# Expert tile loop: row transposes and their high/low split moved one pair ahead, with three split buffers instead of two

A Trainium2 kernel in raw Bass, reviewed for correctness before it was run.

## The reference

~~~python
import numpy as np
import jax
import jax.numpy as jnp
def _softmax(x, axis=-1):
    return jax.nn.softmax(x, axis=axis)
def _gelu(x):
    return jax.nn.gelu(x, approximate=True)
def _silu(x):
    return jax.nn.silu(x)
def _sigmoid(x):
    return jax.nn.sigmoid(x)
def _layernorm(x, axis=-1, eps=1e-05):
    m = jnp.mean(x, axis=axis, keepdims=True)
    v = jnp.var(x, axis=axis, keepdims=True)
    return (x - m) / jnp.sqrt(v + eps)
def _scatter_add(tgt, idx, src, axis=0):
    return tgt.at[idx].add(src)
def _segment_sum(src, seg, n):
    return jax.ops.segment_sum(src, seg, n)
kernel_name = 'mk_xattn_ffn_d1_seqx_r4_7a5432'
def setup_inputs(seed: int=0):
    np.random.seed(seed)
    _w = jnp.asarray
    def _rec_inputs():
        import jax
        import jax.numpy as jnp
        _rk = jax.random.key(seed)
        x = -0.0003929 + 0.9999 * jax.random.normal(jax.random.fold_in(_rk, 1), (32, 112, 256), jnp.float32)
        _lenS = 112 - jax.random.randint(jax.random.fold_in(_rk, 7), (32,), 0, max(1, 112 // 4) + 1, jnp.int32)
        _lenS2 = 375 - jax.random.randint(jax.random.fold_in(_rk, 8), (32,), 0, max(1, 375 // 4) + 1, jnp.int32)
        _ctx_768P = jax.random.normal(jax.random.fold_in(_rk, 11), (32, 16, 192), jnp.float32)
        _ctx_768c = jax.random.dirichlet(jax.random.fold_in(_rk, 511), 0.3 * jnp.ones((16,), jnp.float32), (32, 375))
        _ctx_768t = jnp.einsum('bsk,bkd->bsd', _ctx_768c, _ctx_768P)
        _ctx_768t = _ctx_768t * jax.lax.rsqrt(jnp.mean(jnp.square(_ctx_768t)) + 1e-12) * 0.953939
        ctx_768 = -7.36909e-05 + 0.999899 * (_ctx_768t + 0.3 * jax.random.normal(jax.random.fold_in(_rk, 611), (32, 375, 192), jnp.float32))
        return (x, ctx_768)
    x, ctx_768 = _rec_inputs()
    def _L0_xattn_setup():
        import jax, jax.numpy as jnp
        import numpy as np
        EPS = 1e-05
        def layernorm(x, g, b):
            mu = jnp.mean(x, axis=-1, keepdims=True)
            var = jnp.mean(jnp.square(x - mu), axis=-1, keepdims=True)
            return (x - mu) * jax.lax.rsqrt(var + EPS) * g + b
        key = jax.random.key(seed)
        ks = jax.random.split(key, 12)
        B, L1, L2 = (8, 512, 512)
        D1, D2, E = (256, 192, 256)
        s1, s2, se = (D1 ** (-0.5), D2 ** (-0.5), E ** (-0.5))
        return {'modality1': jax.random.normal(ks[0], (B, L1, D1), jnp.float32), 'modality2': jax.random.normal(ks[1], (B, L2, D2), jnp.float32), 'ln1_g': jnp.ones((D1,), jnp.float32), 'ln1_b': jnp.zeros((D1,), jnp.float32), 'ln2_g': jnp.ones((D2,), jnp.float32), 'ln2_b': jnp.zeros((D2,), jnp.float32), 'Wq': jax.random.normal(ks[2], (D1, E), jnp.float32) * s1, 'bq': jax.random.normal(ks[3], (E,), jnp.float32) * 0.01, 'Wk': jax.random.normal(ks[4], (D2, E), jnp.float32) * s2, 'bk': jax.random.normal(ks[5], (E,), jnp.float32) * 0.01, 'Wv': jax.random.normal(ks[6], (D2, E), jnp.float32) * s2, 'bv': jax.random.normal(ks[7], (E,), jnp.float32) * 0.01, 'Wo': jax.random.normal(ks[8], (E, D1), jnp.float32) * se, 'bo': jax.random.normal(ks[9], (D1,), jnp.float32) * 0.01}
    _L0_xattn_all = _L0_xattn_setup()
    _L0_xattn_in = {k: v for k, v in _L0_xattn_all.items() if k in ('ln1_g', 'ln1_b', 'ln2_g', 'ln2_b', 'Wq', 'bq', 'Wk', 'bk', 'Wv', 'bv', 'Wo', 'bo')}
    del _L0_xattn_all
    def _L0_ffn_setup():
        import jax, jax.numpy as jnp
        import numpy as np
        H = 256
        I = 128
        E = 8
        K = 2
        SI = I * 2
        B, S = (2, 256)
        def _mlp(x, gw, uw, dw):
            return jax.nn.silu(x @ gw.T) * (x @ uw.T) @ dw.T
        key = jax.random.key(seed)
        ks = jax.random.split(key, 9)
        s = 0.02
        return {'x': jax.random.normal(ks[0], (B, S, H), jnp.float32), 'gate_w': jax.random.normal(ks[1], (E, H), jnp.float32) * s, 'lb_bias': jnp.zeros((E,), jnp.float32), 'expert_gate_w': jax.random.normal(ks[2], (E, I, H), jnp.float32) * s, 'expert_up_w': jax.random.normal(ks[3], (E, I, H), jnp.float32) * s, 'expert_down_w': jax.random.normal(ks[4], (E, H, I), jnp.float32) * s, 'shared_gate_w': jax.random.normal(ks[5], (SI, H), jnp.float32) * s, 'shared_up_w': jax.random.normal(ks[6], (SI, H), jnp.float32) * s, 'shared_down_w': jax.random.normal(ks[7], (H, SI), jnp.float32) * s}
    _L0_ffn_all = _L0_ffn_setup()
    _L0_ffn_in = {k: v for k, v in _L0_ffn_all.items() if k in ('gate_w', 'lb_bias', 'expert_gate_w', 'expert_up_w', 'expert_down_w', 'shared_gate_w', 'shared_up_w', 'shared_down_w')}
    del _L0_ffn_all
    return {'x': x, 'ctx_768': ctx_768, 'L0_xattn_ln1_g': _L0_xattn_in['ln1_g'], 'L0_xattn_ln1_b': _L0_xattn_in['ln1_b'], 'L0_xattn_ln2_g': _L0_xattn_in['ln2_g'], 'L0_xattn_ln2_b': _L0_xattn_in['ln2_b'], 'L0_xattn_Wq': _L0_xattn_in['Wq'], 'L0_xattn_bq': _L0_xattn_in['bq'], 'L0_xattn_Wk': _L0_xattn_in['Wk'], 'L0_xattn_bk': _L0_xattn_in['bk'], 'L0_xattn_Wv': _L0_xattn_in['Wv'], 'L0_xattn_bv': _L0_xattn_in['bv'], 'L0_xattn_Wo': _L0_xattn_in['Wo'], 'L0_xattn_bo': _L0_xattn_in['bo'], 'L0_ffn_gate_w': _L0_ffn_in['gate_w'], 'L0_ffn_lb_bias': _L0_ffn_in['lb_bias'], 'L0_ffn_expert_gate_w': _L0_ffn_in['expert_gate_w'], 'L0_ffn_expert_up_w': _L0_ffn_in['expert_up_w'], 'L0_ffn_expert_down_w': _L0_ffn_in['expert_down_w'], 'L0_ffn_shared_gate_w': _L0_ffn_in['shared_gate_w'], 'L0_ffn_shared_up_w': _L0_ffn_in['shared_up_w'], 'L0_ffn_shared_down_w': _L0_ffn_in['shared_down_w']}
def reference(x, ctx_768, L0_xattn_ln1_g, L0_xattn_ln1_b, L0_xattn_ln2_g, L0_xattn_ln2_b, L0_xattn_Wq, L0_xattn_bq, L0_xattn_Wk, L0_xattn_bk, L0_xattn_Wv, L0_xattn_bv, L0_xattn_Wo, L0_xattn_bo, L0_ffn_gate_w, L0_ffn_lb_bias, L0_ffn_expert_gate_w, L0_ffn_expert_up_w, L0_ffn_expert_down_w, L0_ffn_shared_gate_w, L0_ffn_shared_up_w, L0_ffn_shared_down_w):
    import jax
    import jax.numpy as jnp
    def _L0_xattn_ref(modality1, modality2, ln1_g, ln1_b, ln2_g, ln2_b, Wq, bq, Wk, bk, Wv, bv, Wo, bo):
        import jax, jax.numpy as jnp
        import numpy as np
        EPS = 1e-05
        def layernorm(x, g, b):
            mu = jnp.mean(x, axis=-1, keepdims=True)
            var = jnp.mean(jnp.square(x - mu), axis=-1, keepdims=True)
            return (x - mu) * jax.lax.rsqrt(var + EPS) * g + b
        E = Wq.shape[1]
        scaling = E ** (-0.5)
        x1 = layernorm(modality1, ln1_g, ln1_b)
        x2 = layernorm(modality2, ln2_g, ln2_b)
        q = x1 @ Wq + bq
        k = x2 @ Wk + bk
        v = x2 @ Wv + bv
        scores = jnp.einsum('bqe,bke->bqk', q, k) * scaling
        attn = jax.nn.softmax(scores, axis=-1)
        ctx = jnp.einsum('bqk,bke->bqe', attn, v)
        return ctx @ Wo + bo
    def _L0_ffn_ref(x, gate_w, lb_bias, expert_gate_w, expert_up_w, expert_down_w, shared_gate_w, shared_up_w, shared_down_w):
        import jax, jax.numpy as jnp
        import numpy as np
        H = 256
        I = 128
        E = 8
        K = 2
        SI = I * 2
        B, S = (2, 256)
        def _mlp(x, gw, uw, dw):
            return jax.nn.silu(x @ gw.T) * (x @ uw.T) @ dw.T
        b, s, h = x.shape
        xf = x.reshape(-1, h)
        logits = xf @ gate_w.T + lb_bias
        scores = jax.nn.sigmoid(logits.astype(jnp.float32))
        topw, topi = jax.lax.top_k(scores, K)
        topw = (topw / (topw.sum(-1, keepdims=True) + 1e-08)).astype(x.dtype)
        out = jnp.zeros_like(xf)
        for e in range(E):
            m = topi == e
            sel = m.any(axis=-1)
            cnt = m.sum()
            wmean = (topw * m).sum() / jnp.maximum(cnt, 1).astype(topw.dtype)
            y = _mlp(xf, expert_gate_w[e], expert_up_w[e], expert_down_w[e])
            out = out + jnp.where(sel[:, None], y * wmean, jnp.zeros((), x.dtype))
        out = out.reshape(b, s, h)
        out = out + _mlp(x, shared_gate_w, shared_up_w, shared_down_w)
        return out
    x = x + _L0_xattn_ref(_layernorm(x, axis=-1), ctx_768, L0_xattn_ln1_g, L0_xattn_ln1_b, L0_xattn_ln2_g, L0_xattn_ln2_b, L0_xattn_Wq, L0_xattn_bq, L0_xattn_Wk, L0_xattn_bk, L0_xattn_Wv, L0_xattn_bv, L0_xattn_Wo, L0_xattn_bo)
    x = x + _L0_ffn_ref(_layernorm(x, axis=-1), L0_ffn_gate_w, L0_ffn_lb_bias, L0_ffn_expert_gate_w, L0_ffn_expert_up_w, L0_ffn_expert_down_w, L0_ffn_shared_gate_w, L0_ffn_shared_up_w, L0_ffn_shared_down_w)
    return x
_drawn_inputs = setup_inputs
def setup_inputs(seed=0):
    import zlib
    import numpy as np
    out = dict(_drawn_inputs(seed))
    spreads = {'L0_xattn_ln1_g': (1.0, 0.2),
     'L0_xattn_ln1_b': (0.0, 0.428),
     'L0_xattn_ln2_g': (1.0, 0.2),
     'L0_xattn_ln2_b': (0.0, 0.1),
     'L0_ffn_lb_bias': (0.0, 0.8)}
    factors = {'L0_xattn_bq': 8.0,
     'L0_xattn_bk': 8.0,
     'L0_xattn_bv': 6.719,
     'L0_xattn_bo': 6.341,
     'L0_ffn_gate_w': 8.0,
     'L0_ffn_expert_gate_w': 7.834,
     'L0_ffn_expert_up_w': 7.705,
     'L0_ffn_expert_down_w': 7.742,
     'L0_ffn_shared_gate_w': 3.915,
     'L0_ffn_shared_up_w': 3.888,
     'L0_ffn_shared_down_w': 3.87}
    for name, (base, spread) in spreads.items():
        noise = np.random.default_rng([zlib.crc32(name.encode()), seed]).standard_normal(out[name].shape)
        drawn = base * np.exp(spread * noise) if base else spread * noise
        out[name] = jnp.asarray(drawn.astype(out[name].dtype))
    for name, factor in factors.items():
        out[name] = (out[name] * factor).astype(out[name].dtype)
    return out
~~~

## The kernel before

This version passed the check below.

Parts that the change does not touch are left out, as marked.

~~~python
from contextlib import ExitStack
import math
import concourse.bass as bass
from concourse import mybir
F32 = mybir.dt.float32
F32R = mybir.dt.float32r
BF16 = mybir.dt.bfloat16
I32 = mybir.dt.int32
ALU = mybir.AluOpType
ACT = mybir.ActivationFunctionType
AX = mybir.AxisListType
EPS = 1e-5
NOWHERE = float(2 ** 20)
ROUNDED = float(2 ** 30)
GROUP = 4
TILE = 128
def attention_and_experts(nc, x, ctx_in, wq_t, wq, wk_t, wk, wv_t, wv, wo, g2_rows, columns, b2_columns,
                          bo, gate_w_t, lb_rows, gate_up_t, down_t, region_rows, expert_ids, tile_ids, tile_starts,
                          token_ids, row_ids,
                          expert_rows, token_rows, out):
    B, T, D = x.shape
    K, DC = ctx_in.shape[1:]
    KT = 3
    KP = K // KT
    DT = D // 128
    FA = DC + 2
    FH = FA // 2
    E = lb_rows.shape[1]
    UNITS = down_t.shape[1]
    SHARED = UNITS - E
    BLOCK = GROUP * T
    NB = B // GROUP
    R = B * T
    NT = tile_ids.shape[1]
    NK = tile_starts.shape[1]
    SW = token_rows.shape[1]
    SCALE = float(D) ** -0.5
    CHUNKS = 8
    CHUNK = gate_up_t.shape[1] // CHUNKS
    RING = 16
    PAIRS = NT // 2
    MOST = (2 * R + E * (TILE - 1)) // TILE
    FIELD = 3
    QUAD = 4
    GATE_UP = DT * 2 * 128
    FIRST = 5
    INS = 5
    OUTS = 5
    DESTS = 8
    LOW_STEPS = 4
    WEIGHTS_IN = 30
    FROM, UPTO = 16512, 229344
    LAST = 44
# ... lines 54 to 59 left out
    with top:
# ... lines 61 to 72 left out
        def ps(name, shape):
            return top.enter_context(nc.psum_tensor(name, shape, F32))
        def sem(name):
            return top.enter_context(nc.semaphore(name))
# ... lines 77 to 79 left out
        def valid(b):
            return 0 <= b < B
        def pair(p):
            return 0 <= p < PAIRS
        X = sb("x_sb", [T, B, D])
        XNT = sb("xn_t_all", [128, DT, B * T])
        GUH = sb("gate_up_hi", [128, 2 * DT * UNITS, 128], F32R)
        GUL = sb("gate_up_lo", [128, 2 * DT * UNITS, 128], F32R)
        ROUTE = sb("route", [T, 2, B, E])
        ID = sb("identity", [128, 128])
        ER = sb("region_first", [128, E])
        BEFORE = sb("before", [128, E, E])
        TOKEN = sb("returned_row", [T, B])
        SLOT = sb("send_rows", [T, B, 2], I32)
        ONES = sb("ones", [T, 128])
        WARM = sb("warm_up", [T, 1])
        ONESB = sb("ones_bf", [T, T], BF16)
        TRIB = sb("earlier_bf", [T, T], BF16)
        STAGE_IDS = sb("stage_ids_sb", [128, NT])
        EI = sb("expert_ids_sb", [128, E])
        ROWI = sb("row_ids_sb", [128, 1])
        ROWB = sb("row_first", [T, 1])
        PLACE = sb("tile_place", [128, 1])
        EX = sb("exp_minus", [T, GROUP, E])
        EX1 = sb("one_plus_exp", [T, GROUP, E])
        SC = sb("route_scores", [T, GROUP, E])
        GT = sb("greater", [T, GROUP, E, E])
        GE = sb("greater_equal", [T, GROUP, E, E])
        AHEAD = sb("is_ahead", [T, GROUP, E, E])
        RK = sb("rank", [T, GROUP, E])
        SELB = sb("selected_bf", [T, GROUP + 1, E], BF16)
        NEXT = sb("region_next", [T, NB + 1, E])
        ROWS = sb("region_rows_group", [T, GROUP, E])
        CH = sb("chosen_rows", [T, GROUP, E])
        CMAX = sb("chosen_max", [T, GROUP])
        CSUM = sb("chosen_sum", [T, GROUP])
        SS = sb("selected_scores", [T, GROUP, E])
        SM = sb("score_sum", [T, GROUP])
        SE = sb("score_sum_eps", [T, GROUP])
        SI = sb("score_sum_inv", [T, GROUP])
        COL = sb("columns_sb", [128, 5, DT])
        B2C = sb("b2_columns_sb", [DC // 2, 2])
        LBR = sb("lb_rows_sb", [T, E])
        GW = sb("gate_w_sb", [128, DT, E])
        G2 = sb("g2_sb", [128, DC])
        WKA = sb("wk_aug", [128, DT, FA])
        WVA = sb("wv_aug", [128, DT, FA])
        G1S = sb("g1_scaled", [128, DT])
        TQ = sb("q_bias", [128, DT])
        A = sb("a_sb", [128, DT, FA])
        C = sb("c_sb", [FH, 2])
        VO = sb("vo_sb", [FH, 2, D])
        HALF = sb("minus_half", [128, 5])
        STG = sb("stage", [128, 2, CHUNK])
        ST = sb("stats", [128, 5, 6])
        MV = sb("mean_var", [128, 4, 5, 2])
        VE = sb("var_eps", [128, 4, 5])
        RS = sb("rstd", [128, 4, 5])
        NM = sb("minus_mean_rstd", [128, 4, 5])
        NMAX = sb("minus_max", [T, 4])
        L = sb("row_sum", [T, 4])
        RL = sb("row_sum_inv", [T, 4])
        LG = sb("logits_sb", [T, GROUP, E])
        RAW = sb("ctx_raw", [KP, 4, KT, DC])
# ... lines 144 to 146 left out
        QT = sb("q_t", [FH, 2, 2, 2 * T])
        X2T = sb("ctx_norm_t", [FH, 2, 2, K])
        P = sb("probs", [T, 2, K])
        PT = sb("probs_t", [KP, 2, KT, T])
        CT = sb("context_t", [FH, 2, 2, T])
        sb("setup_and_plan", [128, DT * BLOCK])
        SEND = sb("send", [128, RING, SW])
        WDH = sb("down_hi", [128, SHARED, D], F32R)
        WDL = sb("down_lo", [128, SHARED, D], F32R)
        XSH = sb("xn_hi", [128, 2, DT, BLOCK], F32R)
        XSL = sb("xn_lo", [128, 2, DT, BLOCK], F32R)
        HH0 = sb("hidden_hi", [128, 2, BLOCK], F32R)
        PART = sb("totals_parts", [T, 2, E])
        TOT = sb("totals", [128, 2, E])
        CNT = sb("counts", [128, E])
        INV = sb("counts_inv", [128, E])
        WHOLE = sb("whole_tiles", [T, NB + 1, E])
        NEW = sb("new_tiles", [T, NB, E])
        AHEAD_OF = sb("tiles_ahead", [T, NB, E])
        ALL_AHEAD = sb("tiles_of_blocks", [T, NB])
        STAGE_END = sb("stage_end", [T, NB, E])
        OF = sb("of_stage", [T, 4, NB, E])
        TX = sb("tile_stage", [NT, 1])
        MINE1 = sb("tile_stage_cut", [NT, 1])
        ROWF = sb("tile_row_f", [NT, 1])
        TILES = sb("tiles", [NT, 4])
        TROW = sb("tile_row", [1, NT], I32)
        TAB = sb("tile_words", [1, PAIRS // QUAD], I32)
        EVEN = sb("even_units", [1, PAIRS])
        PK = sb("tile_units", [1, PAIRS])
        PK2 = sb("tile_units2", [1, PAIRS // 2])
        PK4 = sb("tile_units4", [1, PAIRS // QUAD])
        DEST = sb("row_to", [128, DESTS, 2], I32)
        SECOND = sb("is_second", [128, 2, 2])
        DESTF = sb("row_to_f", [128, 2, 2])
        WQT, _ = over("setup_and_plan", "wq_t_sb", [128, DT, D])
        WKT, _ = over("setup_and_plan", "wk_t_sb", [128, DT, DC], skip=4 * DT * D)
        WVT, _ = over("x_norm_t", "wv_t_sb", [128, DT, DC])
        WQ, _ = over("stage", "wq_sb", [128, DT, D])
        WO, _ = over("stage", "wo_sb", [128, DT, D], skip=4 * CHUNK)
        WK, _ = over("x_norm", "wk_sb", [DC // 2, 2, D])
        WV, _ = over("x_norm", "wv_sb", [DC // 2, 2, D], skip=8 * D)
        SG, _ = over("stage", "silu", [128, 2, BLOCK])
        WDS, _ = over("stage", "down_shared", [128, SHARED, D])
        HF, end = over("g2_sb", "hidden", [128, 2, BLOCK])
        assert end <= where["g1_scaled"]
        HL00, _ = over("context_t", "hidden_lo", [128, BLOCK], F32R)
        HL01, _ = over("vo_sb", "hidden_lo1", [128, BLOCK], F32R)
        HH1, end = over("ctx_norm", "hidden_hi_odd", [128, 2, BLOCK], F32R)
        HL1, end = over("ctx_norm", "hidden_lo_odd", [128, 2, BLOCK], F32R, end - where["ctx_norm"])
        assert end <= where["x_norm"]
        def hh(n, u):
            return (HH0, HH1)[n % 2][:, u, :]
        def hl(n, u):
            return HL1[:, u, :] if n % 2 else (HL00, HL01)[u][:, :]
        EXPERT = E * D
        WDE, end = over("ctx_raw", "down_experts", [128, E, D])
        assert end + 12 * NT <= where["ctx_norm"]
        MINE, SKIP, WMT = (over("down_experts", name, [128, NT], skip=4 * EXPERT + 4 * a * NT)[0]
                           for a, name in enumerate(("tile_mine", "tile_skip", "tile_weight")))
        WDEX, end = over("x_norm", "down_experts_halves", [128, E, 2, D], F32R)
        assert 2 * D == GATE_UP
        assert end <= where["probs_t"]
        TH, end = over("probs_t", "tile_hidden", [TILE, 2, 2, TILE])
        assert end <= where["context_t"]
        TSG, _ = over("context_t", "tile_silu", [128, 2, 2, TILE])
        XT = [over(*b)[0] for b in
              [("ctx_norm", "tile0", [TILE, 2, SW], F32, 16 * BLOCK + 64), ("greater", "tile1", [TILE, 2, SW])] +
              [("ctx_norm", f"tile{j}", [TILE, 2, SW], F32, 32 * (SW // 4 + 1) * (j - 2)) for j in range(2, INS)]]
        assert where["tile0"] + 8 * SW <= where["x_norm"] and where["tile1"] + 8 * SW <= where["rank"]
        assert where["tile4"] + 8 * SW <= where["tile0"]
        XTH, _ = over("send", "tile_t_hi", [128, 2, 4 * TILE], F32R)
        XTL, _ = over("send", "tile_t_lo", [128, 2, 4 * TILE], F32R, 32 * TILE)
        YO = [over(*b)[0] for b in (("send", "tile_out0", [TILE, 2, D], F32, 64 * TILE),
                                    ("send", "tile_out1", [TILE, 2, D], F32, 80 * TILE),
                                    ("x_norm", "tile_out2", [TILE, 2, D], F32, 8 * EXPERT),
                                    ("context_t", "tile_out3", [TILE, 2, D], F32, 16 * TILE),
                                    ("route", "tile_out4", [TILE, 2, D]))]
        assert where["tile_out2"] + 8 * D <= where["probs_t"] and where["tile_out3"] + 8 * D <= where["send"]
        THH, _ = over("send", "tile_hidden_t_hi", [128, 2, 2 * TILE], F32R, 96 * TILE)
        THL, end = over("send", "tile_hidden_t_lo", [128, 2, 2 * TILE], F32R, 112 * TILE)
        assert end <= where["send"] + 4 * RING * SW
        PAST, end = over("setup_and_plan", "past", [NT, NB, E])
        OH, end = over("setup_and_plan", "one_hot", [NT, NB, E], skip=end - where["setup_and_plan"])
        OFT, end = over("setup_and_plan", "of_tile_parts", [NT, 4, NB, E], skip=end - where["setup_and_plan"])
        DIAG, end = over("setup_and_plan", "tiles_diagonal", [NT, 4, NT], skip=end - where["setup_and_plan"])
        assert end <= where["send"]
        TCB, end = over("greater", "tiles_before", [T, NB - 2, E, E])
        assert end <= where["is_ahead"]
        assert 8 * GROUP * D <= 4 * (FIRST + 2) * BLOCK
        BACK = [over(*b)[0] for b in
                (("ctx_raw", "back0", [T, GROUP, 2, D]),
# ... lines 239 to 242 left out
        def pairs_through(n):
            return -(-tiles_through(n) // 2)
        def width(p):
            return min(2, MOST - 2 * p)
        x2t_ps = ps("x2t_ps", [128, 2, 512])
# ... lines 248 to 253 left out
        LOGITS = 2 * 2 * T
        TOTALS = tr_ps[:, 0:2 * E]
        SPREAD = tr_ps[:, 0:4 * NT].rearrange("p (a n) -> p a n", n=NT)
        g_ps = x2t_ps
        u_ps = (s_ps, pt_ps)
        d_ps = (ct_ps, o_ps)
        ht_ps = (tr_ps, q_ps)
        def sums_ps(n):
            return ht_ps if n in (FIRST - 1, NB - 1) else d_ps
        setup_full = sem("setup_full")
        consts_full = sem("consts_full")
# ... lines 265 to 373 left out
        ROUTED = {s: (4 * s + 10, 4 * s + 10, 4 * s + 11, 4 * s + 12, 4 * s + 13) for s in range(NB - 3)}
# ... lines 375 to 377 left out
        LOGITS_AT = {2 * p + 7: p for p in range(13)} | {32: 13, 34: 14, 35: 15}
        BIASED_AT = {2 * p + 7: p for p in range(12)} | {32: 12, 33: 13, 35: 14, 36: 15}
# ... lines 380 to 392 left out
        GATED = {31 + k: divmod(k, SHARED) for k in range(9)} | {41: (4, 1)}
        PRODUCT = {32 + k: divmod(k, SHARED) for k in range(8)} | {41: (4, 0), 42: (4, 1)}
        LOW = {33 + k: divmod(k, SHARED) for k in range(8)} | {42: (4, 0), 43: (4, 1)}
        DOWN_AT = {35: 0, 37: 1, 39: 2, 41: 3}
        FINISH_AT = {36: 0, 38: 1, 40: 2, 43: 3}
        def sent_of(j, pairs):
            return sum(16 * width(p) for p in range(j, pairs, OUTS))
        def loaded(p):
            return sum(16 * width(q) for q in range(p % INS, p + 1, INS))
        FETCH_AT = {18: (0, 0), 19: (0, 1), 22: (1, 0), 23: (1, 1), 25: (2, 0), 26: (2, 1), 29: (3, 0), 30: (3, 1)}
        AS_THEY_COME, BY_TURNS = ((0, 0), (0, 1), (1, 0), (1, 1)), ((0, 0), (1, 0), (0, 1), (1, 1))
        HALVES_AT, LOWER_AT = {4: FIRST, 6: FIRST + 1}, {5: FIRST, 7: FIRST + 1}
        ADD_AT = {20 + 4 * n + k: (n, k) for n in range(4) for k in range(4)}
        RETURNED_AT = {FIRST: [FIRST - 1, FIRST]} | {n: [n] for n in range(FIRST + 1, NB)}
        BESIDE_O = 30
# ... lines 408 to 415 left out
        N_SETUP = 10
        WARM_UP = 28
        @block.sync
        def _(sp):
# ... lines 420 to 466 left out
            def load(p):
# ... lines 468 to 475 left out
                for k in range(width(p)):
                    sp.dma_start(XT[p % INS][:, k, :], token_rows[bass.ds(rows[k], TILE), :])\
                        .then_inc(tile_full[p % INS], 16)
            back = expert_rows.rearrange("(t b w) d -> t b w d", w=2, t=T)
            def fetch(n, h):
# ... lines 481 to 513 left out
            for j in range(OUTS):
                sp.wait_ge(ty_sent[j], sent_of(j, PAIRS))
            sp.wait_ge(stored, 16 * (NB + 1))
        @block.gpsimd
        def _(pool):
            nc.gpsimd.memset(ID[:, :], 0.0).then_inc(cleared, 1)
            nc.gpsimd.memset(BEFORE[:, :, :], 1.0).then_inc(cleared, 1)
            nc.gpsimd.memset(SEND[:, RING - 1, 0:D], 0.0).then_inc(cleared, 1)
# ... lines 522 to 531 left out
            pool.wait_ge(made, 4)
            def send(b, both):
                pool.wait_ge(slot_ready, 4 * (b // GROUP + 1))
                pool.wait_ge(xn_ready, b + 1)
# ... lines 536 to 542 left out
            def lower(n):
                pool.wait_ge(xhi_ready, n + 1)
                need(pool, xlo_ready, n)
                nc.gpsimd.tensor_tensor(XSL[:, n % 2, :, :], XNT[:, :, n * BLOCK:(n + 1) * BLOCK],
                                        XSH[:, n % 2, :, :].bitcast(F32), ALU.subtract).then_inc(xlo_ready, 1)
            def step(i):
                j = i % 4
# ... lines 550 to 564 left out
                if 0 <= i < CHUNKS:
                    pool.wait_ge(whi_ready, i + 1)
                    n = CHUNK // 128
                    nc.gpsimd.tensor_tensor(GUL[:, i * n:(i + 1) * n, :],
                                            STG[:, i % 2, :].rearrange("p (a b) -> p a b", b=128),
                                            GUH[:, i * n:(i + 1) * n, :].bitcast(F32),
                                            ALU.subtract).then_inc(wlo_ready, 1)
                for b in sends(i):
                    send(b, (1,) if valid(i + 3) else (0, 1))
# ... lines 574 to 589 left out
        def _(dve):
# ... lines 591 to 733 left out
            def lower(n):
                dve.wait_ge(xhi_ready, n + 1)
                dve.wait_ge(xlo_ready, n)
                nc.vector.tensor_tensor(XSL[:, n % 2, :, :], XNT[:, :, n * BLOCK:(n + 1) * BLOCK],
                                        XSH[:, n % 2, :, :].bitcast(F32), ALU.subtract).then_inc(xlo_ready, 1)
            def finish(n):
                dve.wait_ge(d_done, n + 1)
# ... lines 741 to 934 left out
            dve.wait_ge(plan, 6)
            nc.vector.tensor_scalar(ROWF[:, :], TILES[:, 0:1], place_of_tile, -float(TILE), ALU.subtract, ALU.mult)\
                .then_inc(plan, 1)
            dve.wait_ge(plan, 7)
            nc.vector.tensor_tensor(TILES[:, 0:1], ROWF[:, :], TILES[:, 1:2], ALU.min).then_inc(plan, 1)
            dve.wait_ge(plan, 8)
            nc.vector.tensor_tensor(TILES[:, 1:2], ROWF[:, :], TILES[:, 0:1], ALU.subtract).then_inc(plan, 1)
            dve.wait_ge(plan, 9)
            nc.vector.tensor_tensor(DIAG[:, :, :], ID[0:NT, 0:NT].unsqueeze(1).broadcast_to([NT, 4, NT]),
                                    TILES[:, :].unsqueeze(2).broadcast_to([NT, 4, NT]), ALU.mult)\
                .then_inc(diag_ready, 1)
# ... lines 946 to 955 left out
            nc.vector.tensor_copy(WMT[:, :], SPREAD[:, 3, :]).then_inc(table_ready, 1)
            dve.wait_ge(plan, 11)
            nc.vector.scalar_tensor_tensor(out=PK2[:, :], in0=PK[:, 1:PAIRS:2], scalar=float(1 << 2 * FIELD),
                                           in1=PK[:, 0:PAIRS:2], op0=ALU.mult, op1=ALU.add).then_inc(plan, 1)
            dve.wait_ge(plan, 14)
            nc.vector.scalar_tensor_tensor(out=PK4[:, :], in0=PK2[:, 1:PAIRS // 2:2], scalar=float(1 << 4 * FIELD),
                                           in1=PK2[:, 0:PAIRS // 2:2], op0=ALU.mult, op1=ALU.add).then_inc(plan, 1)
            dve.wait_ge(plan, 15)
            nc.vector.tensor_copy(TAB[:, :], PK4[:, :]).then_inc(table_ready, 1)
            for i in range(40, LAST + 1):
                step(i)
            dve.wait_ge(table_ready, 3)
            def tile_step(i):
                if pair(i):
                    dve.wait_ge(tthi_ready, i + 1)
                    need(dve, tg_done, i - 1)
                    n = width(i) * DT * TILE
                    nc.vector.tensor_tensor(XTL[:, i % 2, 0:n], d_ps[i % 2][:, 0:n], XTH[:, i % 2, 0:n].bitcast(F32),
                                            ALU.subtract).then_inc(ttlo_ready, 1)
                if pair(i - 3):
                    p = i - 3
                    dve.wait_ge(thhi_ready, p + 1)
                    need(dve, ty_done, p - 1)
                    n = width(p) * TILE
                    nc.vector.tensor_tensor(THL[:, p % 2, 0:n], ht_ps[p % 2][:, 0:n],
                                            THH[:, p % 2, 0:n].bitcast(F32), ALU.subtract).then_inc(thlo_ready, 1)
                if pair(i - 1):
                    p = i - 1
                    dve.wait_ge(tsilu_ready, p + 1)
                    need(dve, tht_done, p - 1)
                    n = width(p)
                    nc.vector.tensor_tensor(TH[:, p % 2, 0:n, :],
                                            g_ps[:, p % 2, :].rearrange("p (k g n) -> p k g n", k=2, g=2)[:, 0:n, 1, :],
                                            TSG[:, p % 2, 0:n, :], ALU.mult).then_inc(th_ready, 1)
                if pair(i):
                    dve.wait_ge(tile_full[i % INS], loaded(i))
                    need(dve, destf_ready, i - 1)
                    n = width(i)
                    nc.vector.tensor_tensor(SECOND[:, i % 2, 0:n], XT[i % INS][:, 0:n, D + 1], MINE[:, 2 * i:2 * i + n],
                                            ALU.is_gt).then_inc(second_ready, 1)
                if pair(i - 1):
                    p = i - 1
                    dve.wait_ge(second_ready, p + 1)
                    need(dve, dest_ready, p - 1)
                    n = width(p)
                    nc.vector.scalar_tensor_tensor(out=DESTF[:, p % 2, 0:n], in0=SECOND[:, p % 2, 0:n],
                                                   scalar=1.0, in1=XT[p % INS][:, 0:n, D], op0=ALU.mult,
                                                   op1=ALU.add).then_inc(destf_ready, 1)
                if pair(i - 2):
                    p = i - 2
                    dve.wait_ge(destf_ready, p + 1)
                    if p >= DESTS:
                        dve.wait_ge(ty_sent[(p - DESTS) % OUTS], sent_of((p - DESTS) % OUTS, p - DESTS + 1))
                    n = width(p)
                    nc.vector.tensor_tensor(DEST[:, p % DESTS, 0:n], DESTF[:, p % 2, 0:n], SKIP[:, 2 * p:2 * p + n],
                                            ALU.add).then_inc(dest_ready, 1)
                if i < LOW_STEPS:
                    dve.wait_ge(dhi_ready, 2)
                    some = slice(E // LOW_STEPS * i, E // LOW_STEPS * (i + 1))
                    nc.vector.tensor_tensor(WDEX[:, some, 1, :], WDE[:, some, :],
                                            WDEX[:, some, 0, :].bitcast(F32),
                                            ALU.subtract).then_inc(dlo_ready, 1)
                if i == 0:
                    finish(FIRST - 1)
# ... lines 1020 to 1041 left out
        def _(act):
# ... lines 1043 to 1048 left out
            def silu(n, u):
                q = SHARED * n + u
                act.wait_ge(g_done, q + 1)
                need(act, h_ready, q - 1)
                nc.scalar.activation(SG[:, u, :], g_ps[:, u, 0:BLOCK], ACT.Silu).then_inc(silu_ready, 1)
            def negexp(s):
                act.wait_ge(lg_ready, 2 * s + 2)
                nc.scalar.activation(EX[:, :, :], LG[:, :, :], ACT.Exp, scale=-1.0).then_inc(negexp_ready, 1)
            def hidden_upper(n, u):
# ... lines 1058 to 1060 left out
                if n == 1:
                    act.wait_ge(ct_done, B)
                nc.scalar.activation(hh(n, u), HF[:, u, :], ACT.Copy).then_inc(hhi_ready, 1)
            def step(i):
                j = i % 4
# ... lines 1066 to 1077 left out
                if valid(i + 2):
                    act.wait_ge(x2t_done, i + 3)
                    need(act, s_done, i + 1)
                    nc.scalar.activation(X2T[:, i % 2, :, :], x2t_ps[0:FH, :, 0:K], ACT.Copy).then_inc(x2t_ready, 1)
                if i % 2 == 0 and valid(i + 2):
                    p = (i + 2) // 2
# ... lines 1084 to 1117 left out
                if 0 <= i < CHUNKS:
                    act.wait_ge(stage_full[i % 2], 16 * (i // 2 + 1))
                    n = CHUNK // 128
                    nc.scalar.activation(GUH[:, i * n:(i + 1) * n, :],
                                         STG[:, i % 2, :].rearrange("p (a b) -> p a b", b=128), ACT.Copy)\
                        .then_inc(whi_ready, 1)
                if valid(i - 1):
# ... lines 1125 to 1127 left out
                    nc.scalar.activation(CT[:, b % 2, :, :].rearrange("p a b -> p (a b)"), ct_ps[0:FH, 0:2 * T],
                                         ACT.Copy).then_inc(ct_ready, 1)
                if i == CHUNKS + 3:
                    act.wait_ge(shared_full, 16)
                    nc.scalar.activation(WDH[:, :, :], WDS[:, :, :], ACT.Copy).then_inc(dhi_ready, 1)
                if i == 39:
                    act.wait_ge(down_full, 16)
                    act.wait_ge(pt_done, B)
                    act.wait_ge(s_done, B)
                    act.wait_ge(q_done, B // 2)
                    nc.scalar.activation(WDEX[:, :, 0, :], WDE[:, :, :], ACT.Copy).then_inc(dhi_ready, 1)
                if i in (18, 22, 33, 35, 37):
                    halves((18, 22, 33, 35, 37).index(i))
# ... lines 1141 to 1143 left out
            for dst, src in ((LBR[:, :], lb_rows), (GW[:, :, :], two(gate_w_t)), (ER[:, :], region_rows),
                             (TOKEN[:, :], tile_ids[0:T, 0:B])):
                act.dma_start(dst, src).then_inc(tables_full, 16)
            act.wait_ge(vec_made, 1)
            nc.scalar.activation(WARM[:, :], ONES[:, 0:1], ACT.Exp).then_inc(warm, 1)
            act.wait_ge(bias_done, 1)
            for i in range(-5, LAST + 1):
                step(i)
            act.wait_ge(table_ready, 3)
            act.wait_ge(lg_done, B // 2)
            for j in range(RING):
                act.wait_ge(sent[j], 32 * B // RING)
            def tile_step(i):
                if pair(i):
                    act.wait_ge(tt_done, i + 1)
                    need(act, tg_done, i - 1)
                    n = width(i) * DT * TILE
                    nc.scalar.activation(XTH[:, i % 2, 0:n], d_ps[i % 2][:, 0:n], ACT.Copy).then_inc(tthi_ready, 1)
                if pair(i - 3):
                    p = i - 3
                    act.wait_ge(tht_done, p + 1)
                    need(act, ty_done, p - 1)
                    n = width(p) * TILE
                    nc.scalar.activation(THH[:, p % 2, 0:n], ht_ps[p % 2][:, 0:n], ACT.Copy)\
                        .then_inc(thhi_ready, 1)
                if pair(i - 1):
                    p = i - 1
                    act.wait_ge(tg_done, p + 1)
                    need(act, th_ready, p - 1)
                    n = width(p)
                    nc.scalar.activation(TSG[:, p % 2, 0:n, :],
                                         g_ps[:, p % 2, :].rearrange("p (k g n) -> p k g n", k=2, g=2)[:, 0:n, 0, :],
                                         ACT.Silu).then_inc(tsilu_ready, 1)
                if pair(i - 4):
                    p = i - 4
                    act.wait_ge(ty_done, p + 1)
                    need(act, ty_sent[p % OUTS], 32 * (p // OUTS))
                    for k in range(width(p)):
                        nc.scalar.activation(YO[p % OUTS][:, k, :], u_ps[p % 2][:, k * D:(k + 1) * D], ACT.Copy,
                                             scale=WMT[:, 2 * p + k:2 * p + k + 1]).then_inc(ty_ready, 1)
                if i in HALVES_AT:
                    halves(HALVES_AT[i])
            for i in range(PAIRS + 4):
                tile_step(i)
            for n in range(FIRST, NB):
                silu(n, 0)
# ... lines 1190 to 1192 left out
                if n + 2 < NB:
                    halves(n + 2)
        @block.tensor
        def _(pe):
            pe.wait_ge(vec_made, 1)
            for _ in range(WARM_UP):
                nc.tensor.matmul(pt_ps[:, 0:128], ONES[:, :], ONES[:, :], start=True, stop=True)
            pe.wait_ge(setup_full, 16 * N_SETUP)
            for et in range(DT):
                for dt in range(DT):
                    nc.tensor.matmul(tr_ps[:, et:et + 1], WQ[:, dt, et * 128:(et + 1) * 128], COL[:, 1, dt:dt + 1],
                                     start=dt == 0, stop=dt == DT - 1)
            for at, w in ((2, WK), (4, WV)):
# ... lines 1206 to 1307 left out
            def step(i):
# ... lines 1309 to 1377 left out
                if valid(i - 2):
# ... lines 1379 to 1388 left out
                    for h in range(2):
                        last = nc.tensor.matmul(o_ps[0:T, 0:D], CT[:, b % 2, h, :], VO[:, h, :],
                                                start=h == 0, stop=h == 1)
                    last.then_inc(o_done, 1)
# ... lines 1393 to 1397 left out
                if i == 38:
                    pe.wait_ge(part_ready, 1)
                    pe.wait_ge(xnt_ready, B)
                    pe.wait_ge(lg_ready, B // 2)
                    nc.tensor.matmul(TOTALS, ONES[:, :], PART[:, :, :].rearrange("p w e -> p (w e)"),
                                     start=True, stop=True).then_inc(tot_done, 1)
                if i == 40:
                    pe.wait_ge(diag_ready, 1)
                    pe.wait_ge(tot_ready, 1)
                    nc.tensor.matmul(tr_ps[:, 0:4 * NT], ONES[0:NT, :], DIAG[:, :, :].rearrange("p a n -> p (a n)"),
                                     start=True, stop=True).then_inc(spread_done, 1)
                if i in GATED:
                    gate_up(*GATED[i])
                if i in DOWN_AT and i > 35:
                    down(DOWN_AT[i])
            for i in range(-5, LAST):
                step(i)
                if i == -2:
                    fold_values()
            gu_hi, gu_lo = (w.rearrange("p a n -> p (a n)")[:, SHARED * GATE_UP:]
                            for w in (GUH[:, :, :], GUL[:, :, :]))
            wd = WDEX[:, :, :, :].rearrange("p e h n -> p (e h n)")
            def expert_at(p, k):
                bit = FIELD * (2 * (p % QUAD) + k)
                unit = GATE_UP.bit_length() - 1
                word = words[p // QUAD]
                part = ((word >> bit - unit) & (E - 1) * GATE_UP if bit > unit else
                        (word & E - 1 << bit) << unit - bit)
                part = nc.s_assert_within(part, 0, (E - 1) * GATE_UP,
                                          skip_runtime_bounds_check_because="a field has the number of an expert")
                r = pe.alloc_register()
                pe.reg_mov(r, part)
                return pe.snap(r, min_val=0, max_val=(E - 1) * GATE_UP)
            begins = {}
            def tile_step(i):
                if pair(i):
                    pe.wait_ge(tile_full[i % INS], loaded(i))
                    for k in range(width(i)):
                        for kt in range(DT):
                            last = nc.tensor.transpose(d_ps[i % 2][:, (k * DT + kt) * TILE:(k * DT + kt + 1) * TILE],
                                                       XT[i % INS][:, k, kt * 128:(kt + 1) * 128], ID[:, :])
                    last.then_inc(tt_done, 1)
                if pair(i - 3):
                    p = i - 3
                    pe.wait_ge(th_ready, p + 1)
                    for k in range(width(p)):
                        last = nc.tensor.transpose(ht_ps[p % 2][:, k * TILE:(k + 1) * TILE], TH[:, p % 2, k, :],
                                                   ID[:, :])
                    last.then_inc(tht_done, 1)
                if pair(i - 1):
                    p = i - 1
                    pe.wait_ge(ttlo_ready, p + 1)
                    for k in range(width(p)):
                        at = expert_at(p, k)
                        begins[p, k] = at
                        n = 0
                        for kt in range(DT):
                            cols = slice((k * DT + kt) * TILE, (k * DT + kt + 1) * TILE)
                            for w, v in ((gu_hi, XTH), (gu_lo, XTH), (gu_hi, XTL)):
                                last = nc.tensor.matmul(g_ps[:, p % 2, k * 256:(k + 1) * 256], v[:, p % 2, cols],
                                                        w[:, kt * 2 * TILE:][:, bass.ds(at, 2 * TILE)],
                                                        start=n == 0, stop=n == 3 * DT - 1)
                                n += 1
                    last.then_inc(tg_done, 1)
                if pair(i - 4):
                    p = i - 4
                    if p == 0:
                        pe.wait_ge(dlo_ready, 1 + LOW_STEPS)
                    pe.wait_ge(thlo_ready, p + 1)
                    need(pe, ty_ready, 2 * (p - 1))
                    for k in range(width(p)):
                        for n, (h, v) in enumerate(((0, THH), (1, THH), (0, THL))):
                            last = nc.tensor.matmul(u_ps[p % 2][:, k * D:(k + 1) * D],
                                                    v[:, p % 2, k * TILE:(k + 1) * TILE],
                                                    wd[:, h * D:][:, bass.ds(begins[p, k], D)],
# ... lines 1473 to 1476 left out
                                       max_val=(1 << 8 * FIELD) - 1,
                                       skip_runtime_bounds_check_because="it has eight fields") for w in some]
            WORDS = PAIRS // QUAD
            pe.wait_ge(table_ready, 3)
            words = words_of(range(WORDS // 2))
            pe.wait_ge(hlo_ready, SHARED * FIRST)
            pe.wait_ge(hhi_ready, SHARED * FIRST)
            pe.wait_ge(off_ready, NB)
            pe.wait_ge(lg_ready, B // 2)
            pe.wait_ge(tot_ready, 1)
            sums(FIRST - 1, 0, GROUP // 2)
            pe.wait_ge(fin_ready, 2 * (FIRST - 1))
            tile_step(0)
            sums(FIRST - 1, GROUP // 2, GROUP).then_inc(d_done, 1)
            words += words_of(range(WORDS // 2, WORDS))
            pe.wait_ge(h_ready, SHARED * FIRST)
            for i in range(1, PAIRS + 4):
                if i == 3:
                    pe.wait_ge(fin_ready, 2 * FIRST)
                tile_step(i)
                if i == PAIRS + 1:
                    pe.wait_ge(th_ready, PAIRS - 1)
                    gate(FIRST, 0)
                if i == PAIRS + 2:
                    pe.wait_ge(th_ready, PAIRS)
                    gate(FIRST, 1)
            pe.wait_ge(ty_ready, 2 * (PAIRS - 1))
            up(FIRST, 0)
            pe.wait_ge(ty_ready, MOST)
# ... lines 1506 to 1511 left out
def kernel(x, ctx_768, L0_xattn_ln1_g, L0_xattn_ln1_b, L0_xattn_ln2_g, L0_xattn_ln2_b, L0_xattn_Wq, L0_xattn_bq,
# ... lines 1513 to 1519 left out
    T = x.shape[1]
    E = L0_ffn_lb_bias.shape[0]
    tokens = x.shape[0] * T
    tiles = 2 * tokens // 128 + E
    rows = lambda v: np.broadcast_to(v.astype(np.float32), (128, v.shape[0]))
    cols = lambda v: a(v).reshape(2, 128).T
    halves = lambda w: a(w).reshape(-1, 128, a(w).shape[-1])
    gate = np.concatenate([halves(L0_ffn_shared_gate_w), a(L0_ffn_expert_gate_w)])
# ... lines 1528 to 1550 left out
    for name, v in ins.items():
        v = np.ascontiguousarray(v)
        arrays[f"in_{name}"] = v
        args[name] = nc.dram_tensor(f"in_{name}", v.shape, mybir.dt.from_np(v.dtype), kind="ExternalInput").ap()
    out = nc.dram_tensor("out_0", x.shape, F32, kind="ExternalOutput").ap()
    token_rows = nc.dram_tensor("token_rows", [E * tokens, x.shape[2] + 2], F32, kind="Internal").ap()
    expert_rows = nc.dram_tensor("expert_rows", [2 * tokens, x.shape[2]], F32, kind="Internal").ap()
# ... lines 1558 to 1561 left out
~~~

## The change

The expert phase software-pipelines pairs of 128-row tiles across the tensor, scalar and vector engines. This version issues the transposes of pair q one step earlier, so that the split of the transposed rows into a rounded half (`XTH`) and a remainder (`XTL`) is finished well before the gate/up matmuls need it. A third buffer is added for each half, laid over memory idle during the expert phase (`g2_sb` and `stage`). The waits are restated for a ring of three in SBUF over the same two PSUM banks.

~~~diff
--- before.py
+++ after.py
@@ -214,10 +214,15 @@
               [("ctx_norm", "tile0", [TILE, 2, SW], F32, 16 * BLOCK + 64), ("greater", "tile1", [TILE, 2, SW])] +
               [("ctx_norm", f"tile{j}", [TILE, 2, SW], F32, 32 * (SW // 4 + 1) * (j - 2)) for j in range(2, INS)]]
         assert where["tile0"] + 8 * SW <= where["x_norm"] and where["tile1"] + 8 * SW <= where["rank"]
         assert where["tile4"] + 8 * SW <= where["tile0"]
-        XTH, _ = over("send", "tile_t_hi", [128, 2, 4 * TILE], F32R)
-        XTL, _ = over("send", "tile_t_lo", [128, 2, 4 * TILE], F32R, 32 * TILE)
+        XTH = [over(*b)[0] for b in (("send", "tile_t_hi0", [128, 4 * TILE], F32R),
+                                     ("send", "tile_t_hi1", [128, 4 * TILE], F32R, 16 * TILE),
+                                     ("g2_sb", "tile_t_hi2", [128, 4 * TILE], F32R))]
+        XTL = [over(*b)[0] for b in (("send", "tile_t_lo0", [128, 4 * TILE], F32R, 32 * TILE),
+                                     ("send", "tile_t_lo1", [128, 4 * TILE], F32R, 48 * TILE),
+                                     ("stage", "tile_t_lo2", [128, 4 * TILE], F32R))]
+        assert where["g2_sb"] + 16 * TILE <= where["g1_scaled"] and where["stage"] + 16 * TILE <= where["stats"]
         YO = [over(*b)[0] for b in (("send", "tile_out0", [TILE, 2, D], F32, 64 * TILE),
                                     ("send", "tile_out1", [TILE, 2, D], F32, 80 * TILE),
                                     ("x_norm", "tile_out2", [TILE, 2, D], F32, 8 * EXPERT),
                                     ("context_t", "tile_out3", [TILE, 2, D], F32, 16 * TILE),
@@ -964,15 +969,19 @@
             nc.vector.tensor_copy(TAB[:, :], PK4[:, :]).then_inc(table_ready, 1)
             for i in range(40, LAST + 1):
                 step(i)
             dve.wait_ge(table_ready, 3)
+            def rows_lower(q):
+                dve.wait_ge(tthi_ready, q + 1)
+                need(dve, tg_done, q - 2)
+                n = width(q) * DT * TILE
+                nc.vector.tensor_tensor(XTL[q % 3][:, 0:n], d_ps[q % 2][:, 0:n], XTH[q % 3][:, 0:n].bitcast(F32),
+                                        ALU.subtract).then_inc(ttlo_ready, 1)
             def tile_step(i):
-                if pair(i):
-                    dve.wait_ge(tthi_ready, i + 1)
-                    need(dve, tg_done, i - 1)
-                    n = width(i) * DT * TILE
-                    nc.vector.tensor_tensor(XTL[:, i % 2, 0:n], d_ps[i % 2][:, 0:n], XTH[:, i % 2, 0:n].bitcast(F32),
-                                            ALU.subtract).then_inc(ttlo_ready, 1)
+                if i == 0:
+                    rows_lower(0)
+                if pair(i + 1):
+                    rows_lower(i + 1)
                 if pair(i - 3):
                     p = i - 3
                     dve.wait_ge(thhi_ready, p + 1)
                     need(dve, ty_done, p - 1)
@@ -1152,14 +1161,18 @@
             act.wait_ge(table_ready, 3)
             act.wait_ge(lg_done, B // 2)
             for j in range(RING):
                 act.wait_ge(sent[j], 32 * B // RING)
+            def rows_upper(q):
+                act.wait_ge(tt_done, q + 1)
+                need(act, tg_done, q - 2)
+                n = width(q) * DT * TILE
+                nc.scalar.activation(XTH[q % 3][:, 0:n], d_ps[q % 2][:, 0:n], ACT.Copy).then_inc(tthi_ready, 1)
             def tile_step(i):
-                if pair(i):
-                    act.wait_ge(tt_done, i + 1)
-                    need(act, tg_done, i - 1)
-                    n = width(i) * DT * TILE
-                    nc.scalar.activation(XTH[:, i % 2, 0:n], d_ps[i % 2][:, 0:n], ACT.Copy).then_inc(tthi_ready, 1)
+                if i == 0:
+                    rows_upper(0)
+                if pair(i + 1):
+                    rows_upper(i + 1)
                 if pair(i - 3):
                     p = i - 3
                     act.wait_ge(tht_done, p + 1)
                     need(act, ty_done, p - 1)
@@ -1428,16 +1441,19 @@
                 r = pe.alloc_register()
                 pe.reg_mov(r, part)
                 return pe.snap(r, min_val=0, max_val=(E - 1) * GATE_UP)
             begins = {}
+            def transposes(q):
+                pe.wait_ge(tile_full[q % INS], loaded(q))
+                need(pe, ttlo_ready, q - 1)
+                for k in range(width(q)):
+                    for kt in range(DT):
+                        last = nc.tensor.transpose(d_ps[q % 2][:, (k * DT + kt) * TILE:(k * DT + kt + 1) * TILE],
+                                                   XT[q % INS][:, k, kt * 128:(kt + 1) * 128], ID[:, :])
+                last.then_inc(tt_done, 1)
             def tile_step(i):
-                if pair(i):
-                    pe.wait_ge(tile_full[i % INS], loaded(i))
-                    for k in range(width(i)):
-                        for kt in range(DT):
-                            last = nc.tensor.transpose(d_ps[i % 2][:, (k * DT + kt) * TILE:(k * DT + kt + 1) * TILE],
-                                                       XT[i % INS][:, k, kt * 128:(kt + 1) * 128], ID[:, :])
-                    last.then_inc(tt_done, 1)
+                if pair(i + 1):
+                    transposes(i + 1)
                 if pair(i - 3):
                     p = i - 3
                     pe.wait_ge(th_ready, p + 1)
                     for k in range(width(p)):
@@ -1445,17 +1461,18 @@
                                                    ID[:, :])
                     last.then_inc(tht_done, 1)
                 if pair(i - 1):
                     p = i - 1
-                    pe.wait_ge(ttlo_ready, p + 1)
+                    if not pair(i + 1):
+                        pe.wait_ge(ttlo_ready, p + 1)
                     for k in range(width(p)):
                         at = expert_at(p, k)
                         begins[p, k] = at
                         n = 0
                         for kt in range(DT):
                             cols = slice((k * DT + kt) * TILE, (k * DT + kt + 1) * TILE)
-                            for w, v in ((gu_hi, XTH), (gu_lo, XTH), (gu_hi, XTL)):
-                                last = nc.tensor.matmul(g_ps[:, p % 2, k * 256:(k + 1) * 256], v[:, p % 2, cols],
+                            for w, v in ((gu_hi, XTH[p % 3]), (gu_lo, XTH[p % 3]), (gu_hi, XTL[p % 3])):
+                                last = nc.tensor.matmul(g_ps[:, p % 2, k * 256:(k + 1) * 256], v[:, cols],
                                                         w[:, kt * 2 * TILE:][:, bass.ds(at, 2 * TILE)],
                                                         start=n == 0, stop=n == 3 * DT - 1)
                                 n += 1
                     last.then_inc(tg_done, 1)
@@ -1485,13 +1502,13 @@
             pe.wait_ge(lg_ready, B // 2)
             pe.wait_ge(tot_ready, 1)
             sums(FIRST - 1, 0, GROUP // 2)
             pe.wait_ge(fin_ready, 2 * (FIRST - 1))
-            tile_step(0)
+            transposes(0)
             sums(FIRST - 1, GROUP // 2, GROUP).then_inc(d_done, 1)
             words += words_of(range(WORDS // 2, WORDS))
             pe.wait_ge(h_ready, SHARED * FIRST)
-            for i in range(1, PAIRS + 4):
+            for i in range(PAIRS + 4):
                 if i == 3:
                     pe.wait_ge(fin_ready, 2 * FIRST)
                 tile_step(i)
                 if i == PAIRS + 1:
~~~

## The check

The check is the build for the chip, then a run in the instruction-level simulator with its race detector on. The run must end, and the outputs must be finite and agree with the reference within bounds. The ways it can end:

A. it passes
B. a data race: two accesses to the same memory (SBUF, PSUM or DRAM) that nothing orders, a PSUM bank conflict among them
C. a semaphore race: a wait that different increments can meet, or an increment or clear that is not ordered with a wait and can change what the wait sees
D. deadlock or hang: instructions wait on each other for ever, whether the build finds the cycle, the simulator stops, or the run times out
E. NaN or inf turns up in an output or on the way
F. wrong values: finite, but they differ from the reference by more than the check allows
G. a read of memory that was never written or still holds another tile's data, or an access out of bounds
H. the build refuses the kernel: no space, an operand or instruction that the hardware rules do not allow, or a check of the builder such as low-precision accumulation
I. the chip stops the program with an error

## The review, before the run

Sizes: BLOCK is 448, NT is 64, PAIRS is 32 and MOST is 63, so pair 31 has width 1. Some helpers are not shown. `need(e, s, n)` is taken as a wait only when n is positive, as the old `need(dve, tg_done, i - 1)` at i = 0 already required.

**PSUM `d_ps`, two banks.** PE writes `d_ps[q % 2]`; ACT and then DVE read it. Its former content is pair q-2, released when `ttlo_ready` reaches q-1. `transposes` says exactly `need(pe, ttlo_ready, q - 1)`, and DVE's step follows ACT's through `tthi_ready`. For pairs 0 and 1, `pe.wait_ge(fin_ready, 2 * (FIRST - 1))` covers the earlier sums in both banks. Block 4's sums use `ht_ps`, which is first overwritten at step 3, after the `2 * FIRST` wait. Safe.

**Dropped wait before the gate matmul.** At PE step i the matmul of pair i-1 needs `ttlo_ready` at i. `transposes(i + 1)` has just waited for i. At steps 31 and 32, `if not pair(i + 1)` restores the explicit wait. Step 1 waits for 1. Safe.

**Ring of three.** Buffer q % 3 last held pair q-3, whose matmul brings `tg_done` to q-2. Both `rows_upper` and `rows_lower` wait for q-2. That matmul itself followed DVE's read of `XTH`. Safe.

**New overlay on `g2_sb`.** `XTH[2]` takes 2048 bytes under `HF`, which takes 3584. It is first written for pair 2, after `tt_done` reaches 3. PE had by then waited `hlo_ready` and `hhi_ready` for `SHARED * FIRST` = 10, so every reader of `HF` through block 4 is done. `HF` is next written for block 5, after `silu` and hence after `gate(FIRST, 0)` at PE step 33. The last matmul on `XTH[2]` is pair 29 at step 30. Safe.

**New overlay on `stage`.** `XTL[2]` lies under `SG`. The last early reader of `SG` is the block 4 product, counted in `h_ready` and waited for by PE. Its next writer is `silu(FIRST, 0)`, after `g_done` from step 33. ACT has also waited `tg_done` past pair 29. `WDS` and `STG` are long dead. Safe.

**Addresses.** The four buffers left in `send` sit at 0, 2048, 4096 and 6144, the same bytes as before, ending at `tile_out0` (8192). The new assertion bounds the other two; `stage` is 5120 bytes.

**Deadlock.** DVE step 0 now holds `rows_lower(1)` ahead of `finish(FIRST - 1)`. It needs PE's `transposes(1)`, which comes after the second half of the sums but before the `i == 3` wait on `fin_ready`. No cycle. PE step i needs DVE work from step i-1 at the latest. DVE step i needs PE step i's transposes, the first thing PE does there.

**Loads.** PE step i now needs load i+1. With `INS` = 5, load q reuses the buffer of pair q-5, which DVE finishes around step q-4, while PE wants it at step q-1. SP also fetches returned rows between loads. If the hidden `tiles_through` is the bound (2·448·(n+1) + 1016)//128, blocks 0 to 3 need 7, 11, 14 and 18 pairs. Sending the last of those, m = 6, 10, 13 and 17, now requires load m+5: 11, 15, 18 and 22. The fetches start at 18, 22, 25 and 29, so the margin is ample.

**Counts.** `tt_done`, `tthi_ready` and `ttlo_ready` each rise once per pair, 32 in all. Pair 0 is issued once on each engine: `transposes(0)` outside PE's loop, `if i == 0` on the others. PE's loop now starts at 0, whose step does only `transposes(1)`.

**Operands and numerics.** Shapes, F32R writes and the three-product order are unchanged; only the buffer is chosen differently.

Least trusted is the lifetime of the two overlays against lines not shown, above all DVE's tail and SP's `load`. Nothing visible uses `HF` or `SG` inside the expert phase.

Chances: A 0.87, B 0.05, C 0.01, D 0.03, E 0.005, F 0.015, G 0.01, H 0.01, I 0.

Forecast: A

## The result

The version passed the check. It also gave the right result on a Trainium2 chip.

## An earlier try

An earlier version of this change failed with a data race:

~~~text
RaceCondition: Single-core race (core 0)
WRITE(tile_silu_167) without proper synchronization with prior op WRITE(tile_t_lo2_178) which is DVE instruction #871, but this WRITE is only synchronized with DVE instructions through #866.
Prior Instruction I-3768 : DVE TensorTensor wait:S[tile_t_hi_ready]>=3 out=[dt.float32r@tile_t_lo2_178_set:[[512, 128], [1, 512]]] in=[dt.float32@ct_ps_set:[[512, 128], [1, 512]], dt.float32@tile_t_hi2_175_set:[[512, 128], [1, 512]]] op=AluOpType.subtract  update:S[tile_t_lo_ready]++1
Current Instruction I-5302 : ACT Activation wait:S[tile_gate_up_done]>=2 out=[dt.float32@tile_silu_167_set+256:[[512, 128], [1, 256]]] in=[dt.float32@x2t_ps_set+512:[[1024, 128], [256, 2], [1, 128]], 0, 1, 0] func=ActivationFunctionType.Silu  update:S[tile_silu_ready]++1
~~~

From that version to this one:

~~~diff
--- before.py
+++ after.py
@@ -214,20 +214,20 @@
               [("ctx_norm", "tile0", [TILE, 2, SW], F32, 16 * BLOCK + 64), ("greater", "tile1", [TILE, 2, SW])] +
               [("ctx_norm", f"tile{j}", [TILE, 2, SW], F32, 32 * (SW // 4 + 1) * (j - 2)) for j in range(2, INS)]]
         assert where["tile0"] + 8 * SW <= where["x_norm"] and where["tile1"] + 8 * SW <= where["rank"]
         assert where["tile4"] + 8 * SW <= where["tile0"]
         XTH = [over(*b)[0] for b in (("send", "tile_t_hi0", [128, 4 * TILE], F32R),
                                      ("send", "tile_t_hi1", [128, 4 * TILE], F32R, 16 * TILE),
                                      ("g2_sb", "tile_t_hi2", [128, 4 * TILE], F32R))]
         XTL = [over(*b)[0] for b in (("send", "tile_t_lo0", [128, 4 * TILE], F32R, 32 * TILE),
                                      ("send", "tile_t_lo1", [128, 4 * TILE], F32R, 48 * TILE),
-                                     ("setup_and_plan", "tile_t_lo2", [128, 4 * TILE], F32R))]
-        assert where["g2_sb"] + 16 * TILE <= where["g1_scaled"] and where["setup_and_plan"] + 16 * TILE <= where["send"]
+                                     ("stage", "tile_t_lo2", [128, 4 * TILE], F32R))]
+        assert where["g2_sb"] + 16 * TILE <= where["g1_scaled"] and where["stage"] + 16 * TILE <= where["stats"]
         YO = [over(*b)[0] for b in (("send", "tile_out0", [TILE, 2, D], F32, 64 * TILE),
                                     ("send", "tile_out1", [TILE, 2, D], F32, 80 * TILE),
                                     ("x_norm", "tile_out2", [TILE, 2, D], F32, 8 * EXPERT),
                                     ("context_t", "tile_out3", [TILE, 2, D], F32, 16 * TILE),
                                     ("route", "tile_out4", [TILE, 2, D]))]
         assert where["tile_out2"] + 8 * D <= where["probs_t"] and where["tile_out3"] + 8 * D <= where["send"]
         THH, _ = over("send", "tile_hidden_t_hi", [128, 2, 2 * TILE], F32R, 96 * TILE)
         THL, end = over("send", "tile_hidden_t_lo", [128, 2, 2 * TILE], F32R, 112 * TILE)
         assert end <= where["send"] + 4 * RING * SW
~~~

## Which parts matter

Each of these was run through the same check:

- the change without its part at lines 1449 to 1449 (from `pe.wait_ge(ttlo_ready, p + 1)`) of the kernel before: passed the check

## Why

The change holds because each shared place has a wait that names the right pair, and because the two new overlays lie where no other tile shown reaches while they are in use.

**The overlay decides it.** The earlier try put `tile_t_lo2` on `setup_and_plan`. `context_t` is declared just before that as `[FH, 2, 2, T]`, or 1792 bytes per partition. `tile_silu` is laid over `context_t` with 2048 bytes, so it runs 256 bytes past its end. The odd half of `tile_silu` is bytes 1024 to 2047, the `+256` elements of the report, and it hits the first 256 bytes of `tile_t_lo2`.

The report's waits give the pairs. `tile_t_hi_ready>=3` is `q + 1`, so DVE wrote the remainder of pair 2. `tile_gate_up_done>=2` is `p + 1`, so ACT wrote the silu of pair 1. The matmul of pair 1 comes after `transposes(3)`, whose wait covers `ttlo_ready` only up to 2. Nothing orders ACT after the third split.

The old assertion, `where["setup_and_plan"] + 16 * TILE <= where["send"]`, bounded only the far end. By the same arithmetic `tile_out3`, at byte 2048 from `context_t`, also lay in that range; no report shows that second overlap.

Moving that one buffer to `stage`, with its assertion, is the only difference between the two versions, and the moved version passes. There the competitor is `SG`. Its block 4 reads precede `pe.wait_ge(h_ready, SHARED * FIRST)`. Its next write follows `gate(FIRST, 0)` at PE step 33, while the last pair in the third buffer, 29, is multiplied at step 30. `XTH[2]` lies under `HF` with the same margins: the `hlo_ready` and `hhi_ready` waits come first, and block 5 writes come only after its gate.

**PSUM reuse.** Pair q writes bank q % 2 after `need(pe, ttlo_ready, q - 1)`, which is the split of pair q-2. DVE's split follows ACT's copy through `tthi_ready`, so one wait covers both readers. With `q - 2` there, the transposes could overwrite a bank still being read (not run).

**The matmul's input.** At PE step i, `transposes(i + 1)` waits for `ttlo_ready` at i, and the matmul of pair i-1 needs exactly i. So `if not pair(i + 1)` only removes a repeated wait; the run that kept the old unconditional wait also passed. At steps 31 and 32 there is no call of `transposes` and the explicit wait remains. Dropping it there as well would leave the last two products without their own wait; they would rest on the `th_ready` wait of the same step, whose product DVE issues after that split (not run).

**Ring of three.** `need(act, tg_done, q - 2)` and its DVE twin free the buffer of pair q-3. Keeping `q - 2` with only two buffers would let a split overwrite rows still being multiplied (not run).

**No cycle.** On PE, the row transposes open step i and need, besides the load, the split of pair i-1, done at DVE step i-2 (step 0 for pair 0). Pair 0 is started once on each engine, so the three counters rise 32 times.

The evidence does not say whether the change is faster. The order of loads and fetches on SP rests partly on lines left out; the completed run shows that they do not block.

## On a chip

The chip run also gave the right result, so little is left open for these inputs. The Trainium skill's page "PSUM — Partial Sum Buffer" says that two engines in one bank and quadrant at once raise an error and can return wrong data. The `tt_done`, `tthi_ready` and `ttlo_ready` waits in the code order the three engines on each bank of `d_ps` from pair to pair, and no run shown covers other inputs.

## The review in hindsight

The forecast was right. It was decided by counting each new wait against the pair that last held the resource: `q - 1` for the bank, `q - 2` for the ring, and step 30 against step 33 for the overlays. Its claim that the wait inside `transposes` covers the matmul agrees with the run that kept the explicit wait and also passed. It also named the two overlays, in their lifetime, as the place of least trust, and an overlay is what failed in the earlier try, there through its byte range.

There is one real gap. Under "Addresses" the review says "The new assertion bounds the other two", which settles only the far end of each new buffer. It then asks about `HF` and `SG`, the tiles based on the same names. It never asks whether a tile based on an earlier name runs past that name's end into the new buffer, which is how `tile_silu` met `tile_t_lo2` in the earlier try.

The printed code allows part of that check. The shown overlays on `greater` are bounded by `rank` and by `is_ahead`, before `g2_sb`, and `tile_out4` fills `route` exactly at 2048 bytes. The remaining `BACK` entries are left out, so the check cannot be finished from the text.

## What to carry to other kernels

When a buffer is laid over memory named for another tensor, list every overlay by byte range and not by base name. A tile based on the tensor before it may spill in, and an assertion on the new buffer's end does not see that. When a pipeline stage moves one step earlier, restate each wait as "which pair last held this bank or buffer", and check the last steps, where the moved stage no longer runs and its wait is gone.
